# A change to a kernel

A Trainium2 kernel in Tile for eight cores. Each change is traced through the code before it is run; then its result is given, and at the end why.

## The inputs

From the reference program:

~~~python
kernel_name = 'mk_adaln_d1_jaxref_r8_c57417'
~~~

The reference program's inputs, by name, type and shape, before any split over the cores:

~~~text
L0_attn_x: bfloat16 [4, 512, 256]
L0_attn_wq_codes: bfloat16 [256, 2048]
L0_attn_wq_scales: bfloat16 [8, 2048]
L0_attn_bq: bfloat16 [2048]
L0_attn_wk_codes: bfloat16 [256, 2048]
L0_attn_wk_scales: bfloat16 [8, 2048]
L0_attn_bk: bfloat16 [2048]
L0_attn_wv_codes: bfloat16 [256, 2048]
L0_attn_wv_scales: bfloat16 [8, 2048]
L0_attn_bv: bfloat16 [2048]
L0_attn_wo_codes: bfloat16 [2048, 256]
L0_attn_wo_scales: bfloat16 [64, 256]
L0_attn_bo: bfloat16 [256]
L0_ffn_W: bfloat16 [256, 256]
L0_ffn_gate_w: bfloat16 [8, 256]
L0_ffn_A: bfloat16 [8, 16, 256]
L0_ffn_B: bfloat16 [8, 256, 16]
L0_c: bfloat16 [4, 256]
L0_wmod: bfloat16 [256, 1536]
~~~

## The kernel

This version passes the check below.

~~~python
import concourse.bass as bass
import concourse.tile as tile
from concourse import mybir
from concourse.libnrt import (
    PhysicalAddress,
    get_dma_mask_from_physical,
    logical_to_physical_core_id,
)
F32 = mybir.dt.float32
F16 = mybir.dt.float16
BF = mybir.dt.bfloat16
ALU = mybir.AluOpType
ACTF = mybir.ActivationFunctionType
AX = mybir.AxisListType.X
POOL = mybir.EngineType.Pool
SCALE = 1.0 / float(128.0**0.5)
HPB = ("core_a", "core_b")
def input_shard_spec():
    cols = (None, "hbm")
    return {
        "L0_attn_x": (HPB, None, None),
        "L0_attn_wq_codes": cols,
        "L0_attn_wk_codes": cols,
        "L0_attn_wv_codes": cols,
        "L0_attn_wq_scales": cols,
        "L0_attn_wk_scales": cols,
        "L0_attn_wv_scales": cols,
        "L0_attn_bq": ("hbm",),
        "L0_attn_bk": ("hbm",),
        "L0_attn_bv": ("hbm",),
        "L0_attn_wo_codes": ("hbm", None),
        "L0_attn_wo_scales": ("hbm", None),
        "L0_c": (HPB, None),
    }
def _peer(arm, rank):
    logical = arm.logical - arm.logical % 8 + rank
    phys = logical_to_physical_core_id(logical, arm.node_id_4, trn_type="TRN2")
    mask = get_dma_mask_from_physical(int(arm) % 128, phys)
    return PhysicalAddress.from_phys(phys, node_id=arm.node_id_4), mask
def kernel(tc: tile.TileContext, ins: dict, outs: list) -> None:
    nc = tc.nc
    out = outs[0]
    g = {k.replace("L0_attn_", "").replace("L0_", ""): v for k, v in ins.items()}
    with (
        tc.tile_pool(name="const", bufs=1) as cp,
        tc.tile_pool(name="work", bufs=2) as wp,
        tc.tile_pool(name="ps_s", bufs=3, space=bass.MemoryType.PSUM) as ps_s,
        tc.tile_pool(name="ps_t", bufs=2, space=bass.MemoryType.PSUM) as ps_t,
        tc.tile_pool(name="ps_o", bufs=1, space=bass.MemoryType.PSUM) as ps_o,
        tc.tile_pool(name="ps_ot", bufs=1, space=bass.MemoryType.PSUM) as ps_ot,
        tc.tile_pool(name="ps_y", bufs=1, space=bass.MemoryType.PSUM) as ps_y,
    ):
        ENG = mybir.EngineType
        x_sb = cp.tile([128, 4, 256], BF, name="x_sb")
        c2 = cp.tile([2, 128], BF, name="c2")
        wma = cp.tile([128, 2, 512], BF, name="wma")
        wmb = cp.tile([128, 2, 1024], BF, name="wmb")
        wmv = g["wmod"].rearrange("(j p) n -> p j n", p=128)
        codes = {}
        scb = {}
        w16 = {}
        for n in ("k", "q", "v"):
            codes[n] = cp.tile([128, 2, 1024], BF, name=f"codes_{n}")
            scb[n] = cp.tile([128, 1024], BF, name=f"scb_{n}")
            w16[n] = cp.tile([128, 2, 1024], F16, name=f"w16_{n}")
        def load_codes(eng, n):
            eng.dma_start(
                out=codes[n][:], in_=g[f"w{n}_codes"].rearrange("(p j) n -> p j n", j=2)
            )
        def load_scales(eng, n):
            eng.dma_start(
                out=scb[n][:],
                in_=g[f"w{n}_scales"][:, :].unsqueeze(1).broadcast_to([8, 16, 1024]),
            )
        def dequant(n, f):
            cs = slice(f * 512, f * 512 + 512)
            nc.vector.tensor_tensor(
                w16[n][:, :, cs], codes[n][:, :, cs],
                scb[n][:, cs].unsqueeze(1).broadcast_to([128, 2, 512]), op=ALU.mult,
            )
        def mod_cols(wm, first, name, step):
            pm = ps_y.tile([128, 256], F32, name="pm", tag="y")
            for m in range(4):
                lo = first + (m // 2) * 256
                if step == 2:
                    sl = slice(lo + m % 2, lo + 256, 2)
                else:
                    sl = slice(lo + (m % 2) * 128, lo + (m % 2) * 128 + 128)
                for j in range(2):
                    nc.tensor.matmul(
                        pm[:, m : m + 1], lhsT=wm[:, j, sl], rhs=silu[:, j : j + 1],
                        start=(j == 0), stop=(j == 1),
                    )
            t = cp.tile([128, 4], F32, name=name)
            nc.vector.tensor_copy(t[:, 0:2], pm[:, 0:2])
            nc.vector.tensor_scalar(t[:, 2:4], pm[:, 2:4], 1.0, None, op0=ALU.add)
            return t
        def stats(src, name):
            n = src.shape[1]
            st = wp.tile([128, n, 6], F32, name=f"st_{name}")
            mv = wp.tile([128, n, 2], F32, name=f"mv_{name}")
            for t in range(n):
                nc.vector.bn_stats(st[:, t], src[:, t])
            for t in range(n):
                nc.vector.bn_aggr(mv[:, t], st[:, t])
            rs = wp.tile([128, n], F32, name=f"rs_{name}")
            nc.scalar.activation(rs[:], mv[:, :, 1], ACTF.Ln, bias=eps[:], scale=1.0)
            nc.scalar.activation(rs[:], rs[:], ACTF.Exp, scale=-0.5)
            return mv, rs
        ones16 = cp.tile([128, 128], F16, name="ones16")
        eps = cp.tile([128, 1], F32, name="eps")
        ident = cp.tile([128, 128], F16, name="ident")
        identb = cp.tile([128, 128], BF, name="identb")
        c16 = cp.tile([2, 128], F16, name="c16")
        cc_ = cp.tile([128, 2], F32, name="cc_")
        en = cp.tile([128, 2], F32, name="en")
        silu = cp.tile([128, 2], F16, name="silu")
        xn = cp.tile([128, 4, 256], F16, name="xn")
        hT = cp.tile([128, 2, 512], F16, name="hT")
        V = cp.tile([128, 4, 8, 129], F16, name="V")
        codes_o = cp.tile([128, 8, 256], BF, name="codes_o")
        sco = cp.tile([128, 8, 256], BF, name="sco")
        x_own = cp.tile([128, 2, 256], BF, name="x_own")
        bo_sb = cp.tile([1, 256], BF, name="bo_sb")
        rows = cp.tile([24, 128], BF, name="rows")
        fw = cp.tile([128, 2, 256], BF, name="fw")
        fa = cp.tile([128, 256], BF, name="fa")
        fg = cp.tile([8, 256], BF, name="fg")
        fb = cp.tile([128, 2, 8, 16], BF, name="fb")
        cols = cp.tile([128, 24], F32, name="cols")
        bqs = cp.tile([128, 8], F32, name="bqs")
        bvc = cp.tile([128, 8], F16, name="bvc")
        silub = cp.tile([128, 2, 128], F16, name="silub")
        with tc.manual_schedule():
            xv = g["x"][0].rearrange("(t p) d -> p t d", p=128)
            nc.sync.dma_start(out=x_sb[:, 0:2], in_=xv[:, 0:2])
            nc.scalar.dma_start(out=c2[:], in_=g["c"][0, :].rearrange("(j p) -> j p", p=128))
            nc.sync.dma_start(out=x_sb[:, 2:4], in_=xv[:, 2:4])
            nc.scalar.dma_start(out=wma[:], in_=wmv[:, :, 0:512])
            load_codes(nc.sync, "k")
            load_scales(nc.sync, "k")
            nc.scalar.preload_act_table_set("natural_log_exp_and_others")
            par_a = nc.scalar.snap(nc.scalar.partition_id() % 2)
            load_codes(nc.sync, "q")
            load_scales(nc.sync, "q")
            load_codes(nc.sync, "v")
            load_scales(nc.sync, "v")
            nc.sync.dma_start(out=wmb[:], in_=wmv[:, :, 512:1536])
            nc.sync.dma_start(out=codes_o[:], in_=g["wo_codes"].rearrange("(h d) n -> d h n", d=128))
            scv = g["wo_scales"].rearrange("(h b) n -> b h n", b=4)
            for b in range(4):
                nc.sync.dma_start(
                    out=sco[b * 32 : b * 32 + 32], in_=scv[b].unsqueeze(0).broadcast_to([32, 8, 256])
                )
            nc.sync.dma_start(out=fw[:], in_=g["ffn_W"].rearrange("(j p) n -> p j n", p=128))
            nc.sync.dma_start(out=fa[:], in_=g["ffn_A"].rearrange("e r h -> (e r) h"))
            for j in range(2):
                nc.sync.dma_start(
                    out=fb[:, j],
                    in_=g["ffn_B"][:, j * 128 : (j + 1) * 128, :].rearrange("e p r -> p e r"),
                )
            nc.vector.memset(ones16[:], 1.0)
            nc.vector.memset(eps[:], 1e-5)
            nc.gpsimd.affine_select(
                out=ident[:], in_=ones16[:], compare_op=ALU.is_equal, fill=0.0, base=0,
                pattern=[[-1, 128]], channel_multiplier=1,
            )
            for i, b in enumerate(("bq", "bk", "bv")):
                nc.gpsimd.dma_start(
                    out=rows[8 * i : 8 * i + 8, :], in_=g[b].rearrange("(h d) -> h d", d=128)
                )
            par_v = nc.vector.snap(nc.vector.partition_id() % 2)
            par_g = nc.gpsimd.snap(nc.gpsimd.partition_id() % 2)
            nc.gpsimd.dma_start(
                out=x_own[:],
                in_=g["x"][0, bass.ds(par_g * 256, 256), :].rearrange("(t p) d -> p t d", p=128),
            )
            nc.gpsimd.dma_start(out=bo_sb[:], in_=g["bo"][None, :])
            nc.gpsimd.dma_start(out=fg[:], in_=g["ffn_gate_w"][:, :])
            nc.gpsimd.memset(V[:, :, :, 128:129], 1.0)
            mv, rs = stats(x_sb, "ln1")
            nc.vector.tensor_copy(c16[:], c2[:])
            pc = ps_ot.tile([128, 1024], F16, name="pc", tag="ot")
            nc.tensor.transpose(pc[:, 0:2], c16[:], ident[0:2, 0:2])
            nc.vector.tensor_copy(cc_[:], pc[:, 0:2])
            nc.vector.tensor_scalar(en[:], cc_[:], -1.0, 80.0, op0=ALU.mult, op1=ALU.min)
            nc.scalar.activation(en[:], en[:], ACTF.Exp)
            ph = ps_t.tile([128, 2, 512], F16, name="ph", tag="pt")
            for t in range(4):
                nc.vector.tensor_scalar(
                    xn[:, t], x_sb[:, t], mv[:, t, 0:1], rs[:, t : t + 1],
                    op0=ALU.subtract, op1=ALU.mult,
                )
                if t == 0:
                    nc.vector.tensor_scalar(en[:], en[:], 1.0, None, op0=ALU.add)
                if t == 1:
                    nc.vector.reciprocal(en[:], en[:])
                if t == 2:
                    nc.vector.tensor_tensor(silu[:], en[:], cc_[:], op=ALU.mult)
            for t in range(4):
                if t == 3:
                    moda = mod_cols(wma, 0, "moda", 2)
                for j in range(2):
                    nc.tensor.transpose(
                        ph[:, j, t * 128 : (t + 1) * 128], xn[:, t, j::2], ident[:]
                    )
            for hf in range(2):
                dst = slice(hf * 256, hf * 256 + 256)
                off_v, off_a = ((p * 256 if hf else (1 - p) * 256) for p in (par_v, par_a))
                nc.vector.tensor_scalar(
                    hT[:, 0, dst], ph[:, 0, bass.ds(off_v, 256)],
                    moda[:, 2:3], moda[:, 0:1], op0=ALU.mult, op1=ALU.add,
                )
                nc.scalar.activation(
                    hT[:, 1, dst], ph[:, 1, bass.ds(off_a, 256)], ACTF.Identity,
                    bias=moda[:, 1:2], scale=moda[:, 3:4],
                )
            dequant("k", 0)
            nc.vector.tensor_copy(identb[:], ident[:])
            pr = ps_ot.tile([128, 1024], BF, name="pr", tag="ot")
            nc.tensor.transpose(pr[:, 0:24], rows[:], identb[0:24, 0:24])
            nc.vector.tensor_copy(cols[:], pr[:, 0:24])
            nc.vector.tensor_scalar(bqs[:], cols[:, 0:8], SCALE, None, op0=ALU.mult)
            nc.vector.tensor_copy(bvc[:], cols[:, 16:24])
            dequant("q", 0)
            for j in range(2):
                nc.gpsimd.tensor_scalar(silub[:, j], ones16[:], silu[:, j : j + 1], None, op0=ALU.mult)
        gate = cp.tile([128, 512], F32, name="gate")
        ga16 = cp.tile([128, 256], F16, name="ga16")
        wo16 = cp.tile([128, 8, 256], F16, name="wo16")
        brow = cp.tile([1, 256], F16, name="brow")
        st8 = {}
        def gates():
            pg = ps_s.tile([128, 512], F32, name="pg", tag="s")
            for i, first in enumerate((0, 768)):
                for j in range(2):
                    nc.tensor.matmul(
                        pg[:, i * 256 : (i + 1) * 256], lhsT=silub[:, j],
                        rhs=wmb[:, j, first : first + 256], start=(j == 0), stop=(j == 1),
                    )
            gmag = wp.tile([128, 512], F32, name="gmag")
            nc.scalar.activation(gmag[:], pg[:], ACTF.Abs, scale=2.0)
            gsgn = wp.tile([128, 512], F32, name="gsgn")
            nc.vector.tensor_scalar(gsgn[:], pg[:], 0.0, 0.5, op0=ALU.is_ge, op1=ALU.subtract)
            nc.vector.scalar_tensor_tensor(
                gate[:], gmag[:], 0.5, gsgn[:], op0=ALU.max, op1=ALU.mult
            )
            nc.gpsimd.tensor_copy(ga16[:], gate[:, 0:256])
            st8["modb"] = mod_cols(wmb, 256, "modb", 1)
            wos = cp.tile([128, 8, 256], F16, name="wos")
            for q in range(4):
                sl = slice(2 * q, 2 * q + 2)
                nc.gpsimd.tensor_tensor(wos[:, sl], codes_o[:, sl], sco[:, sl], op=ALU.mult)
                nc.gpsimd.tensor_tensor(
                    wo16[:, sl], wos[:, sl], ga16[:].unsqueeze(1).broadcast_to([128, 2, 256]),
                    op=ALU.mult,
                )
        def bias_row():
            pb = ps_s.tile([128, 512], F32, name="pb", tag="s")
            for h in range(8):
                nc.tensor.matmul(
                    pb[0:1, 0:256], lhsT=bvc[:, h : h + 1], rhs=wo16[:, h], start=(h == 0), stop=(h == 7)
                )
            gbo = cp.tile([1, 256], F32, name="gbo")
            nc.vector.scalar_tensor_tensor(
                gbo[:], bo_sb[:], 0.5, gate[0:1, 0:256], op0=ALU.mult, op1=ALU.mult
            )
            nc.vector.tensor_tensor(brow[:], pb[0:1, 0:256], gbo[:], op=ALU.add)
        KT = cp.tile([128, 8, 512], F16, name="KT")
        QT = cp.tile([128, 8, 512], F16, name="QT")
        def proj(n, h):
            if True:
                p = ps_s.tile([128, 512], F32, name="pkq", tag="s")
                for j in range(2):
                    nc.tensor.matmul(
                        p[:], lhsT=w16[n][:, j, h * 128 : (h + 1) * 128], rhs=hT[:, j],
                        start=(j == 0), stop=(j == 1),
                    )
                if n == "k":
                    nc.scalar.activation(
                        KT[:, h], p[:], ACTF.Identity, bias=cols[:, 8 + h : 9 + h], scale=1.0
                    )
                else:
                    nc.scalar.activation(
                        QT[:, h], p[:], ACTF.Identity, bias=bqs[:, h : h + 1], scale=SCALE
                    )
        def proj_v(f, t):
            p = ps_t.tile([128, 512], F32, name="pv", tag="pt")
            for j in range(2):
                nc.tensor.matmul(
                    p[:], lhsT=hT[:, j, t * 128 : (t + 1) * 128],
                    rhs=w16["v"][:, j, f * 512 : (f + 1) * 512], start=(j == 0), stop=(j == 1),
                )
            nc.vector.tensor_copy(
                V[:, t, f * 4 : f * 4 + 4, 0:128], p[:].rearrange("p (h d) -> p h d", d=128)
            )
        U = {}
        def st_a(u):
            qt, hp = u
            d = U[u] = {}
            d["pexp"] = wp.tile([128, 2, 512], F16, name="pexp", bufs=3)
            nm = wp.tile([128, 2], F32, name="nm", bufs=4)
            d["s"] = []
            for i in range(2):
                h = hp * 2 + i
                s = ps_s.tile([128, 512], F32, name="s", tag="s")
                nc.tensor.matmul(
                    s[:], lhsT=QT[:, h, qt * 128 : (qt + 1) * 128], rhs=KT[:, h], start=True, stop=True
                )
                nc.vector.tensor_reduce(nm[:, i : i + 1], s[:], AX, ALU.max, negate=True)
                nc.scalar.activation(
                    d["pexp"][:, i], s[:], ACTF.Exp, bias=nm[:, i : i + 1], scale=1.0
                )
        def st_b(u):
            d = U[u]
            pt = ps_t.tile([128, 2, 512], F16, name="pt", tag="pt")
            for i in range(2):
                for j in range(4):
                    nc.tensor.transpose(
                        pt[:, i, j * 128 : (j + 1) * 128], d["pexp"][:, i, j * 128 : (j + 1) * 128], ident[:]
                    )
            d["ptsb"] = wp.tile([128, 2, 512], F16, name="ptsb", bufs=3)
            nc.vector.tensor_copy(d["ptsb"][:], pt[:])
        def st_c(u):
            qt, hp = u
            d = U[u]
            o = d["o"] = ps_o.tile([128, 2, 129], F32, name="o", tag="o")
            for i in range(2):
                h = hp * 2 + i
                for j in range(4):
                    nc.tensor.matmul(
                        o[:, i], lhsT=d["ptsb"][:, i, j * 128 : (j + 1) * 128], rhs=V[:, j, h],
                        start=(j == 0), stop=(j == 3),
                    )
            rc = d["rc"] = wp.tile([128, 2, 1], F32, name="rc", bufs=4)
            nc.vector.reciprocal(rc[:], o[:, :, 128:129])
            d["on"] = wp.tile([128, 2, 128], F16, name="on", bufs=3)
            if qt == 0:
                nc.vector.tensor_tensor(
                    d["on"][:], o[:, :, 0:128], rc[:].broadcast_to([128, 2, 128]), op=ALU.mult
                )
        def st_n(u):
            d = U[u]
            if u[0] > 0:
                for i in range(2):
                    nc.scalar.activation(
                        d["on"][:, i], d["o"][:, i, 0:128], ACTF.Copy, scale=d["rc"][:, i]
                    )
        def st_t(u):
            d = U[u]
            ot = d["ot"] = ps_ot.tile([128, 2, 128], F16, name="ot", tag="ot")
            for i in range(2):
                nc.tensor.transpose(ot[:, i], d["on"][:, i], ident[:])
        def st_e(u):
            d = U[u]
            d["osb"] = wp.tile([128, 2, 128], F16, name="osb", bufs=3)
            nc.scalar.activation(d["osb"][:], d["ot"][:], ACTF.Copy)
        Y = {}
        def st_y(u):
            qt, hp = u
            d = U.pop(u)
            if hp == 0:
                Y[qt] = ps_y.tile([128, 256], F32, name="y", tag="y")
            for i in range(2):
                nc.tensor.matmul(
                    Y[qt][:], lhsT=d["osb"][:, i], rhs=wo16[:, hp * 2 + i],
                    start=(hp == 0 and i == 0), stop=False,
                )
            if hp == 3:
                nc.tensor.matmul(Y[qt][:], lhsT=ones16[0:1, :], rhs=brow[:], start=False, stop=True)
        ysend = cp.tile([128, 2, 256], F32, name="ysend")
        recv = cp.tile([128, 2, 256], F32, name="recv")
        def ffn_weights():
            wall = cp.tile([128, 2, 392], F16, name="wall")
            bt = cp.tile([128, 256], F16, name="bt")
            for j in range(2):
                pf = ps_ot.tile([128, 1024], BF, name="pf", tag="ot")
                cs = slice(j * 128, (j + 1) * 128)
                for o_ in range(2):
                    nc.tensor.transpose(pf[:, o_ * 128 : (o_ + 1) * 128], fw[:, o_, cs], identb[:])
                nc.tensor.transpose(pf[:, 256:264], fg[:, cs], identb[0:8, 0:8])
                nc.tensor.transpose(pf[:, 264:392], fa[:, cs], identb[:])
                nc.tensor.transpose(
                    pf[:, 512:640], fb[:, j].rearrange("p e r -> p (e r)"), identb[:]
                )
                nc.vector.tensor_tensor(wall[:, j, 0:256], pf[:, 0:256], gate[:, 256:512], op=ALU.mult)
                nc.scalar.activation(wall[:, j, 256:392], pf[:, 256:392], ACTF.Copy)
                nc.vector.scalar_tensor_tensor(
                    bt[:, cs], pf[:, 512:640], 16.0, gate[:, 256 + j * 128 : 384 + j * 128],
                    op0=ALU.mult, op1=ALU.mult,
                )
            return wall, bt
        def ffn(t, yps, wall, bt, xr, x3):
            modb = st8["modb"]
            x2 = wp.tile([128, 1, 256], F32, name="x2")
            nc.vector.tensor_tensor(x2[:, 0], yps[:], xr[:, t], op=ALU.add)
            mv2, rs2 = stats(x2, "ln2")
            xn2 = wp.tile([128, 256], F16, name="xn2")
            nc.vector.tensor_scalar(
                xn2[:], x2[:, 0], mv2[:, 0, 0:1], rs2[:, 0:1], op0=ALU.subtract, op1=ALU.mult
            )
            p2 = ps_ot.tile([128, 2, 512], F16, name="p2", tag="ot")
            h2T = wp.tile([128, 2, 128], F16, name="h2T")
            for j in range(2):
                nc.tensor.transpose(p2[:, j, 0:128], xn2[:, j * 128 : (j + 1) * 128], ident[:])
            nc.vector.tensor_scalar(
                h2T[:, 0], p2[:, 0, 0:128], modb[:, 2:3], modb[:, 0:1], op0=ALU.mult, op1=ALU.add
            )
            nc.scalar.activation(
                h2T[:, 1], p2[:, 1, 0:128], ACTF.Identity, bias=modb[:, 1:2], scale=modb[:, 3:4]
            )
            f = ps_s.tile([128, 512], F32, name="f", tag="s")
            f1 = ps_y.tile([128, 256], F32, name="f1", tag="y")
            for j in range(2):
                nc.tensor.matmul(
                    f[:, 0:136], lhsT=h2T[:, j], rhs=wall[:, j, 256:392], start=(j == 0), stop=(j == 1)
                )
            for j in range(2):
                nc.tensor.matmul(
                    f1[:], lhsT=h2T[:, j], rhs=wall[:, j, 0:256], start=(j == 0), stop=False
                )
            m8 = wp.tile([128, 8], F32, name="m8")
            nc.vector.max(m8[:], f[:, 0:8])
            nm1 = wp.tile([128, 1], F32, name="nm1")
            nc.vector.tensor_scalar(nm1[:], m8[:, 0:1], -1.0, None, op0=ALU.mult)
            ex = wp.tile([128, 8], F32, name="ex")
            nc.scalar.activation(ex[:], f[:, 0:8], ACTF.Exp, bias=nm1[:], scale=1.0)
            em = wp.tile([128, 8], F32, name="em")
            ss = wp.tile([128, 1], F32, name="ss")
            nc.vector.scalar_tensor_tensor(
                em[:], f[:, 0:8], m8[:, 1:2], ex[:], op0=ALU.is_ge, op1=ALU.mult, accum_out=ss[:]
            )
            rss = wp.tile([128, 1], F32, name="rss")
            nc.vector.reciprocal(rss[:], ss[:])
            hw = wp.tile([128, 8, 16], F16, name="hw")
            nc.vector.scalar_tensor_tensor(
                hw[:], f[:, 8:136].rearrange("p (e r) -> p e r", r=16), rss[:],
                em[:].unsqueeze(2).broadcast_to([128, 8, 16]), op0=ALU.mult, op1=ALU.mult,
            )
            p3 = ps_ot.tile([128, 2, 512], F16, name="p3", tag="ot")
            nc.tensor.transpose(p3[:, 0, 0:128], hw[:].rearrange("p e r -> p (e r)"), ident[:])
            hwT = wp.tile([128, 128], F16, name="hwT")
            nc.vector.tensor_copy(hwT[:], p3[:, 0, 0:128])
            nc.tensor.matmul(f1[:], lhsT=hwT[:], rhs=bt[:], start=False, stop=True)
            nc.vector.tensor_tensor(x3[:], f1[:], x2[:, 0], op=ALU.add)
        gath = cp.tile([128, 2, 8, 256], BF, name="gath")
        with tc.collective(
            replica_groups=[list(range(8))], shared_outs=[recv[:], gath[:]], sems=4
        ) as cc:
            units = [(qt, hp) for qt in range(4) for hp in range(4)]
            nu = len(units)
            xr = cp.tile([128, 2, 256], F32, name="xr")
            def finish_tile(t):
                if t == 0:
                    nc.gpsimd.tensor_tensor(xr[:], recv[:], x_own[:], op=ALU.add)
                x3 = cp.tile([128, 256], BF, name=f"x3_{t}")
                ffn(t, Y[2 + t], st8["wall"], st8["bt"], xr, x3)
                inc = cc.remote_dma_broadcast_einops(
                    gath[:, t], x3[:], remote_sem=cc.sems[1 + t], repeat="R p f -> S p R f"
                )
                cc.wait_inc(cc.sems[1 + t], inc, acquire=[gath[:, t]])
            def send_half():
                for arm in tc.SwitchCoreId([POOL]):
                    pa, mask = _peer(arm, (arm.logical % 8) ^ 1)
                    cc.remote_dma(
                        recv[:], ysend[:], remote_sem=cc.sems[0], pid=pa.pnc,
                        routing_id=pa.rid, dma_engine_mask=mask,
                    )
                    cc.wait_inc(cc.sems[0], bin(mask).count("1"), acquire=[recv[:]])
            def on(k, f):
                if 0 <= k < nu:
                    f(units[k])
            def after_y(k):
                if 0 <= k < nu and units[k][1] == 3:
                    qt = units[k][0]
                    if qt < 2:
                        nc.scalar.activation(ysend[:, qt], Y[qt][:], ACTF.Copy)
                    if qt == 1:
                        send_half()
            def step(i):
                pr = i < 3
                on(i - 3, st_n)
                on(i, st_a)
                on(i - 1, st_b)
                on(i - 3, st_t)
                if pr:
                    proj("k", 2 * i + 2)
                if i == 0:
                    dequant("v", 0)
                    dequant("k", 1)
                    dequant("q", 1)
                on(i - 2, st_c)
                if pr:
                    proj("q", 2 * i + 2)
                if i < 4:
                    proj_v(i // 2, 2 * (i % 2))
                if i == 1:
                    dequant("v", 1)
                on(i - 3, st_e)
                if pr:
                    proj("k", 2 * i + 3)
                on(i - 4, st_y)
                if pr:
                    proj("q", 2 * i + 3)
                if i < 4:
                    proj_v(i // 2, 2 * (i % 2) + 1)
                if i == 1:
                    gates()
                if i == 5:
                    bias_row()
                if i == 9:
                    st8["wall"], st8["bt"] = ffn_weights()
                after_y(i - 4)
            with tc.manual_schedule():
                for h in range(2):
                    proj("k", h)
                    proj("q", h)
                for i in range(15):
                    step(i)
            for i in range(15, nu + 4):
                step(i)
                if i - 4 == 11:
                    finish_tile(0)
            finish_tile(1)
        ov = out[:, :, :].rearrange("b (h t p) d -> t p (b h) d", h=2, p=128)
        for t in range(2):
            nc.sync.dma_start(out=ov[t], in_=gath[:, t])
~~~

## The check

Each version is built for the chip and then run in the instruction-level simulator with its race detector on. The run must end, and the outputs must be finite and agree with the reference within bounds. A version can fail by a data race, a semaphore race, a deadlock, NaN or inf, wrong values, a read of memory that it has not written, or a refusal by the build. The simulator fills memory that was never written with NaN and refuses most reads of bytes that still belong to an earlier tile. Tile gives a tile its slot at its first write; tiles of one tag take their slots in the order in which the code first writes them, while other ready work may be reordered; a deadlock over slots is found when the kernel is built.

## Change 1, to the kernel above

~~~diff
--- before.py
+++ after.py
@@ -130,7 +130,6 @@
         cols = cp.tile([128, 24], F32, name="cols")
         bqs = cp.tile([128, 8], F32, name="bqs")
         bvc = cp.tile([128, 8], F16, name="bvc")
-        silub = cp.tile([128, 2, 128], F16, name="silub")
         with tc.manual_schedule():
             xv = g["x"][0].rearrange("(t p) d -> p t d", p=128)
             nc.sync.dma_start(out=x_sb[:, 0:2], in_=xv[:, 0:2])
@@ -146,18 +145,18 @@
             load_codes(nc.sync, "v")
             load_scales(nc.sync, "v")
             nc.sync.dma_start(out=wmb[:], in_=wmv[:, :, 512:1536])
+            nc.sync.dma_start(out=fw[:], in_=g["ffn_W"].rearrange("(j p) n -> p j n", p=128))
+            nc.sync.dma_start(out=fa[:], in_=g["ffn_A"].rearrange("e r h -> (e r) h"))
+            for j in range(2):
+                nc.sync.dma_start(
+                    out=fb[:, j],
+                    in_=g["ffn_B"][:, j * 128 : (j + 1) * 128, :].rearrange("e p r -> p e r"),
+                )
             nc.sync.dma_start(out=codes_o[:], in_=g["wo_codes"].rearrange("(h d) n -> d h n", d=128))
             scv = g["wo_scales"].rearrange("(h b) n -> b h n", b=4)
             for b in range(4):
                 nc.sync.dma_start(
                     out=sco[b * 32 : b * 32 + 32], in_=scv[b].unsqueeze(0).broadcast_to([32, 8, 256])
-                )
-            nc.sync.dma_start(out=fw[:], in_=g["ffn_W"].rearrange("(j p) n -> p j n", p=128))
-            nc.sync.dma_start(out=fa[:], in_=g["ffn_A"].rearrange("e r h -> (e r) h"))
-            for j in range(2):
-                nc.sync.dma_start(
-                    out=fb[:, j],
-                    in_=g["ffn_B"][:, j * 128 : (j + 1) * 128, :].rearrange("e p r -> p e r"),
                 )
             nc.vector.memset(ones16[:], 1.0)
             nc.vector.memset(eps[:], 1e-5)
@@ -185,7 +184,7 @@
             nc.vector.tensor_copy(cc_[:], pc[:, 0:2])
             nc.vector.tensor_scalar(en[:], cc_[:], -1.0, 80.0, op0=ALU.mult, op1=ALU.min)
             nc.scalar.activation(en[:], en[:], ACTF.Exp)
-            ph = ps_t.tile([128, 2, 512], F16, name="ph", tag="pt")
+            ph = [ps_t.tile([128, 512], F16, name=f"ph{j}", tag="pt") for j in range(2)]
             for t in range(4):
                 nc.vector.tensor_scalar(
                     xn[:, t], x_sb[:, t], mv[:, t, 0:1], rs[:, t : t + 1],
@@ -202,17 +201,17 @@
                     moda = mod_cols(wma, 0, "moda", 2)
                 for j in range(2):
                     nc.tensor.transpose(
-                        ph[:, j, t * 128 : (t + 1) * 128], xn[:, t, j::2], ident[:]
+                        ph[j][:, t * 128 : (t + 1) * 128], xn[:, t, j::2], ident[:]
                     )
             for hf in range(2):
                 dst = slice(hf * 256, hf * 256 + 256)
                 off_v, off_a = ((p * 256 if hf else (1 - p) * 256) for p in (par_v, par_a))
                 nc.vector.tensor_scalar(
-                    hT[:, 0, dst], ph[:, 0, bass.ds(off_v, 256)],
+                    hT[:, 0, dst], ph[0][:, bass.ds(off_v, 256)],
                     moda[:, 2:3], moda[:, 0:1], op0=ALU.mult, op1=ALU.add,
                 )
                 nc.scalar.activation(
-                    hT[:, 1, dst], ph[:, 1, bass.ds(off_a, 256)], ACTF.Identity,
+                    hT[:, 1, dst], ph[1][:, bass.ds(off_a, 256)], ACTF.Identity,
                     bias=moda[:, 1:2], scale=moda[:, 3:4],
                 )
             dequant("k", 0)
@@ -223,49 +222,78 @@
             nc.vector.tensor_scalar(bqs[:], cols[:, 0:8], SCALE, None, op0=ALU.mult)
             nc.vector.tensor_copy(bvc[:], cols[:, 16:24])
             dequant("q", 0)
-            for j in range(2):
-                nc.gpsimd.tensor_scalar(silub[:, j], ones16[:], silu[:, j : j + 1], None, op0=ALU.mult)
-        gate = cp.tile([128, 512], F32, name="gate")
+        mb = cp.tile([128, 4, 2], F32, name="mb")
+        modb = mb[:].rearrange("p a b -> p (a b)")[:, 2:6]
         ga16 = cp.tile([128, 256], F16, name="ga16")
+        wos = cp.tile([128, 8, 256], F16, name="wos")
         wo16 = cp.tile([128, 8, 256], F16, name="wo16")
         brow = cp.tile([1, 256], F16, name="brow")
-        st8 = {}
-        def gates():
-            pg = ps_s.tile([128, 512], F32, name="pg", tag="s")
-            for i, first in enumerate((0, 768)):
+        gbo = cp.tile([1, 256], F16, name="gbo")
+        half = cp.tile([1, 1], F16, name="half")
+        fws = cp.tile([128, 2, 256], F16, name="fws")
+        fas = cp.tile([128, 256], F16, name="fas")
+        fgs = cp.tile([8, 256], F16, name="fgs")
+        fbs = cp.tile([128, 2, 128], F16, name="fbs")
+        wall = cp.tile([128, 2, 520], F16, name="wall")
+        def mod_b():
+            pm = ps_y.tile([128, 256], F32, name="pmb", tag="y")
+            for m in range(8):
                 for j in range(2):
                     nc.tensor.matmul(
-                        pg[:, i * 256 : (i + 1) * 256], lhsT=silub[:, j],
-                        rhs=wmb[:, j, first : first + 256], start=(j == 0), stop=(j == 1),
-                    )
-            gmag = wp.tile([128, 512], F32, name="gmag")
-            nc.scalar.activation(gmag[:], pg[:], ACTF.Abs, scale=2.0)
-            gsgn = wp.tile([128, 512], F32, name="gsgn")
-            nc.vector.tensor_scalar(gsgn[:], pg[:], 0.0, 0.5, op0=ALU.is_ge, op1=ALU.subtract)
-            nc.vector.scalar_tensor_tensor(
-                gate[:], gmag[:], 0.5, gsgn[:], op0=ALU.max, op1=ALU.mult
-            )
-            nc.gpsimd.tensor_copy(ga16[:], gate[:, 0:256])
-            st8["modb"] = mod_cols(wmb, 256, "modb", 1)
-            wos = cp.tile([128, 8, 256], F16, name="wos")
-            for q in range(4):
-                sl = slice(2 * q, 2 * q + 2)
-                nc.gpsimd.tensor_tensor(wos[:, sl], codes_o[:, sl], sco[:, sl], op=ALU.mult)
-                nc.gpsimd.tensor_tensor(
-                    wo16[:, sl], wos[:, sl], ga16[:].unsqueeze(1).broadcast_to([128, 2, 256]),
-                    op=ALU.mult,
-                )
+                        pm[:, m : m + 1], lhsT=wmb[:, j, m * 128 : m * 128 + 128],
+                        rhs=silu[:, j : j + 1], start=(j == 0), stop=(j == 1),
+                    )
+            nc.vector.tensor_copy(mb[:], pm[:, 0:8].rearrange("p (a b) -> p a b", b=2))
+            nc.vector.tensor_scalar(mb[:, 2], mb[:, 2], 1.0, None, op0=ALU.add)
+            gg = mb[:, 0::3]
+            g2 = cp.tile([128, 2, 2], F32, name="g2")
+            sg = cp.tile([128, 2, 2], F32, name="sg")
+            nc.vector.tensor_scalar(sg[:], gg, 0.0, 0.5, op0=ALU.is_ge, op1=ALU.subtract)
+            nc.vector.tensor_scalar(g2[:], gg, 2.0, None, op0=ALU.mult)
+            nc.vector.scalar_tensor_tensor(g2[:], g2[:], -1.0, g2[:], op0=ALU.mult, op1=ALU.max)
+            nc.vector.scalar_tensor_tensor(gg, g2[:], 0.5, sg[:], op0=ALU.max, op1=ALU.mult)
+            dg = cp.tile([128, 2, 128], F16, name="dg")
+            for j in range(2):
+                nc.vector.tensor_scalar(dg[:, j], ident[:], mb[:, 0, j : j + 1], None, op0=ALU.mult)
+            pg = ps_y.tile([128, 256], F32, name="pg", tag="y")
+            nc.tensor.matmul(
+                pg[:], lhsT=ones16[:], rhs=dg[:].rearrange("p a b -> p (a b)"), start=True, stop=True
+            )
+            nc.scalar.activation(ga16[:], pg[:], ACTF.Copy)
+            for j in range(2):
+                nc.gpsimd.tensor_scalar(fws[:, j], fw[:, j], mb[:, 3, j : j + 1], None, op0=ALU.mult)
+                nc.gpsimd.tensor_scalar(
+                    fbs[:, j], fb[:, j].rearrange("p e r -> p (e r)"), mb[:, 3, j : j + 1], 16.0,
+                    op0=ALU.mult, op1=ALU.mult,
+                )
+            nc.gpsimd.tensor_copy(fas[:], fa[:])
+            nc.gpsimd.tensor_copy(fgs[:], fg[:])
+        def wo_first(q):
+            sl = slice(2 * q, 2 * q + 2)
+            nc.gpsimd.tensor_tensor(wos[:, sl], codes_o[:, sl], sco[:, sl], op=ALU.mult)
+        def wo_second(q):
+            sl = slice(2 * q, 2 * q + 2)
+            nc.gpsimd.tensor_tensor(
+                wo16[:, sl], wos[:, sl], ga16[:].unsqueeze(1).broadcast_to([128, 2, 256]),
+                op=ALU.mult,
+            )
         def bias_row():
             pb = ps_s.tile([128, 512], F32, name="pb", tag="s")
+            nc.tensor.matmul(pb[0:1, 0:256], lhsT=half[:], rhs=gbo[:], start=True, stop=False)
             for h in range(8):
                 nc.tensor.matmul(
-                    pb[0:1, 0:256], lhsT=bvc[:, h : h + 1], rhs=wo16[:, h], start=(h == 0), stop=(h == 7)
-                )
-            gbo = cp.tile([1, 256], F32, name="gbo")
-            nc.vector.scalar_tensor_tensor(
-                gbo[:], bo_sb[:], 0.5, gate[0:1, 0:256], op0=ALU.mult, op1=ALU.mult
-            )
-            nc.vector.tensor_tensor(brow[:], pb[0:1, 0:256], gbo[:], op=ALU.add)
+                    pb[0:1, 0:256], lhsT=bvc[:, h : h + 1], rhs=wo16[:, h], start=False, stop=(h == 7)
+                )
+            nc.scalar.activation(brow[:], pb[0:1, 0:256], ACTF.Copy)
+        def ffn_weights(j):
+            pf = ps_y.tile([128, 520], F16, name="pf", tag="y")
+            cs = slice(j * 128, (j + 1) * 128)
+            for o_ in range(2):
+                nc.tensor.transpose(pf[:, o_ * 128 : (o_ + 1) * 128], fws[:, o_, cs], ident[:])
+            nc.tensor.transpose(pf[:, 256:264], fgs[:, cs], ident[0:8, 0:8])
+            nc.tensor.transpose(pf[:, 264:392], fas[:, cs], ident[:])
+            nc.tensor.transpose(pf[:, 392:520], fbs[:, j], ident[:])
+            nc.vector.tensor_copy(wall[:, j], pf[:])
         KT = cp.tile([128, 8, 512], F16, name="KT")
         QT = cp.tile([128, 8, 512], F16, name="QT")
         def proj(n, h):
@@ -370,54 +398,39 @@
                 nc.tensor.matmul(Y[qt][:], lhsT=ones16[0:1, :], rhs=brow[:], start=False, stop=True)
         ysend = cp.tile([128, 2, 256], F32, name="ysend")
         recv = cp.tile([128, 2, 256], F32, name="recv")
-        def ffn_weights():
-            wall = cp.tile([128, 2, 392], F16, name="wall")
-            bt = cp.tile([128, 256], F16, name="bt")
-            for j in range(2):
-                pf = ps_ot.tile([128, 1024], BF, name="pf", tag="ot")
-                cs = slice(j * 128, (j + 1) * 128)
-                for o_ in range(2):
-                    nc.tensor.transpose(pf[:, o_ * 128 : (o_ + 1) * 128], fw[:, o_, cs], identb[:])
-                nc.tensor.transpose(pf[:, 256:264], fg[:, cs], identb[0:8, 0:8])
-                nc.tensor.transpose(pf[:, 264:392], fa[:, cs], identb[:])
-                nc.tensor.transpose(
-                    pf[:, 512:640], fb[:, j].rearrange("p e r -> p (e r)"), identb[:]
-                )
-                nc.vector.tensor_tensor(wall[:, j, 0:256], pf[:, 0:256], gate[:, 256:512], op=ALU.mult)
-                nc.scalar.activation(wall[:, j, 256:392], pf[:, 256:392], ACTF.Copy)
-                nc.vector.scalar_tensor_tensor(
-                    bt[:, cs], pf[:, 512:640], 16.0, gate[:, 256 + j * 128 : 384 + j * 128],
-                    op0=ALU.mult, op1=ALU.mult,
-                )
-            return wall, bt
-        def ffn(t, yps, wall, bt, xr, x3):
-            modb = st8["modb"]
-            x2 = wp.tile([128, 1, 256], F32, name="x2")
-            nc.vector.tensor_tensor(x2[:, 0], yps[:], xr[:, t], op=ALU.add)
+        F = {0: {}, 1: {}}
+        def ffn1(t):
+            d = F[t]
+            x2 = d["x2"] = wp.tile([128, 1, 256], F32, name="x2")
+            nc.vector.tensor_tensor(x2[:, 0], Y[2 + t][:], xr[:, t], op=ALU.add)
             mv2, rs2 = stats(x2, "ln2")
-            xn2 = wp.tile([128, 256], F16, name="xn2")
+            xn2 = d["xn2"] = wp.tile([128, 256], F16, name="xn2")
             nc.vector.tensor_scalar(
                 xn2[:], x2[:, 0], mv2[:, 0, 0:1], rs2[:, 0:1], op0=ALU.subtract, op1=ALU.mult
             )
-            p2 = ps_ot.tile([128, 2, 512], F16, name="p2", tag="ot")
-            h2T = wp.tile([128, 2, 128], F16, name="h2T")
-            for j in range(2):
-                nc.tensor.transpose(p2[:, j, 0:128], xn2[:, j * 128 : (j + 1) * 128], ident[:])
-            nc.vector.tensor_scalar(
-                h2T[:, 0], p2[:, 0, 0:128], modb[:, 2:3], modb[:, 0:1], op0=ALU.mult, op1=ALU.add
-            )
-            nc.scalar.activation(
-                h2T[:, 1], p2[:, 1, 0:128], ACTF.Identity, bias=modb[:, 1:2], scale=modb[:, 3:4]
-            )
+        def ffn2(t):
+            d = F[t]
+            p2 = ps_t.tile([128, 2, 512], F16, name="p2", tag="pt")
+            h2T = d["h2T"] = wp.tile([128, 2, 128], F16, name="h2T")
+            for j in range(2):
+                nc.tensor.transpose(p2[:, j, 0:128], d["xn2"][:, j * 128 : (j + 1) * 128], ident[:])
+            for j in range(2):
+                nc.vector.tensor_scalar(
+                    h2T[:, j], p2[:, j, 0:128], modb[:, 2 + j : 3 + j], modb[:, j : j + 1],
+                    op0=ALU.mult, op1=ALU.add,
+                )
+        def ffn3(t):
+            d = F[t]
+            h2T = d["h2T"]
             f = ps_s.tile([128, 512], F32, name="f", tag="s")
-            f1 = ps_y.tile([128, 256], F32, name="f1", tag="y")
+            f1 = d["f1"] = ps_s.tile([128, 512], F32, name="f1", tag="s")
             for j in range(2):
                 nc.tensor.matmul(
                     f[:, 0:136], lhsT=h2T[:, j], rhs=wall[:, j, 256:392], start=(j == 0), stop=(j == 1)
                 )
             for j in range(2):
                 nc.tensor.matmul(
-                    f1[:], lhsT=h2T[:, j], rhs=wall[:, j, 0:256], start=(j == 0), stop=False
+                    f1[:, 0:256], lhsT=h2T[:, j], rhs=wall[:, j, 0:256], start=(j == 0), stop=False
                 )
             m8 = wp.tile([128, 8], F32, name="m8")
             nc.vector.max(m8[:], f[:, 0:8])
@@ -432,17 +445,24 @@
             )
             rss = wp.tile([128, 1], F32, name="rss")
             nc.vector.reciprocal(rss[:], ss[:])
-            hw = wp.tile([128, 8, 16], F16, name="hw")
+            hw = d["hw"] = wp.tile([128, 8, 16], F16, name="hw")
             nc.vector.scalar_tensor_tensor(
                 hw[:], f[:, 8:136].rearrange("p (e r) -> p e r", r=16), rss[:],
                 em[:].unsqueeze(2).broadcast_to([128, 8, 16]), op0=ALU.mult, op1=ALU.mult,
             )
-            p3 = ps_ot.tile([128, 2, 512], F16, name="p3", tag="ot")
-            nc.tensor.transpose(p3[:, 0, 0:128], hw[:].rearrange("p e r -> p (e r)"), ident[:])
-            hwT = wp.tile([128, 128], F16, name="hwT")
+        def ffn4(t):
+            d = F[t]
+            p3 = ps_t.tile([128, 2, 512], F16, name="p3", tag="pt")
+            nc.tensor.transpose(p3[:, 0, 0:128], d["hw"][:].rearrange("p e r -> p (e r)"), ident[:])
+            hwT = d["hwT"] = wp.tile([128, 128], F16, name="hwT")
             nc.vector.tensor_copy(hwT[:], p3[:, 0, 0:128])
-            nc.tensor.matmul(f1[:], lhsT=hwT[:], rhs=bt[:], start=False, stop=True)
-            nc.vector.tensor_tensor(x3[:], f1[:], x2[:, 0], op=ALU.add)
+        def ffn5(t):
+            d = F[t]
+            nc.tensor.matmul(
+                d["f1"][:, 0:256], lhsT=d["hwT"][:], rhs=wall[:, :, 392:520], start=False, stop=True
+            )
+            x3 = d["x3"] = cp.tile([128, 256], BF, name=f"x3_{t}")
+            nc.vector.tensor_tensor(x3[:], d["f1"][:, 0:256], d["x2"][:, 0], op=ALU.add)
         gath = cp.tile([128, 2, 8, 256], BF, name="gath")
         with tc.collective(
             replica_groups=[list(range(8))], shared_outs=[recv[:], gath[:]], sems=4
@@ -450,13 +470,9 @@
             units = [(qt, hp) for qt in range(4) for hp in range(4)]
             nu = len(units)
             xr = cp.tile([128, 2, 256], F32, name="xr")
-            def finish_tile(t):
-                if t == 0:
-                    nc.gpsimd.tensor_tensor(xr[:], recv[:], x_own[:], op=ALU.add)
-                x3 = cp.tile([128, 256], BF, name=f"x3_{t}")
-                ffn(t, Y[2 + t], st8["wall"], st8["bt"], xr, x3)
+            def gather(t):
                 inc = cc.remote_dma_broadcast_einops(
-                    gath[:, t], x3[:], remote_sem=cc.sems[1 + t], repeat="R p f -> S p R f"
+                    gath[:, t], F[t]["x3"][:], remote_sem=cc.sems[1 + t], repeat="R p f -> S p R f"
                 )
                 cc.wait_inc(cc.sems[1 + t], inc, acquire=[gath[:, t]])
             def send_half():
@@ -504,24 +520,43 @@
                     proj("q", 2 * i + 3)
                 if i < 4:
                     proj_v(i // 2, 2 * (i % 2) + 1)
-                if i == 1:
-                    gates()
+                if i == 0:
+                    mod_b()
+                    nc.gpsimd.memset(half[:], 0.5)
+                    nc.gpsimd.tensor_tensor(gbo[:], bo_sb[:], ga16[0:1, :], op=ALU.mult)
+                    for q in range(4):
+                        wo_second(q)
+                if i in (2, 3):
+                    ffn_weights(i - 2)
                 if i == 5:
                     bias_row()
-                if i == 9:
-                    st8["wall"], st8["bt"] = ffn_weights()
+                if i == 11:
+                    nc.gpsimd.tensor_tensor(xr[:], recv[:], x_own[:], op=ALU.add)
+                if i == 15:
+                    ffn1(0)
+                if i == 16:
+                    ffn2(0)
+                if i == 17:
+                    ffn3(0)
+                if i == 18:
+                    ffn4(0)
                 after_y(i - 4)
             with tc.manual_schedule():
+                for q in range(4):
+                    wo_first(q)
                 for h in range(2):
                     proj("k", h)
                     proj("q", h)
-                for i in range(15):
+                for i in range(nu + 4):
                     step(i)
-            for i in range(15, nu + 4):
-                step(i)
-                if i - 4 == 11:
-                    finish_tile(0)
-            finish_tile(1)
+                ffn1(1)
+                ffn5(0)
+                gather(0)
+                ffn2(1)
+                ffn3(1)
+                ffn4(1)
+                ffn5(1)
+                gather(1)
         ov = out[:, :, :].rearrange("b (h t p) d -> t p (b h) d", h=2, p=128)
         for t in range(2):
             nc.sync.dma_start(out=ov[t], in_=gath[:, t])
~~~

### Trace

1. The hunks in order.
 - `silub` is dropped.
 - The sync DMAs of `fw`, `fa`, `fb` move ahead of `codes_o` and `sco`.
 - `ph` becomes two [128,512] F16 tiles of tag "pt" (2 slots).
 - `gates` becomes `mod_b`, `wo_first`, `wo_second`. New tiles include `mb`, `fws`, `fas`, `fgs`, `fbs`, `wall` [128,2,520], `half`, and F16 `gbo`; PSUM tiles `pmb`, `pg`, `pf` go to tag "y" (1 slot).
 - `bias_row` opens its group with a K=1 matmul of `half` and `gbo`.
 - `ffn` splits into `ffn1`..`ffn5`; `p2`, `p3` move to "pt" and `f1` to "s" (3 slots).
 - `finish_tile` becomes `gather(t)`, and the sum into `xr` moves into `step`.
 - `step` gains work at i = 0, 2, 3, 11 and 15–18. All 20 steps are now in the manual schedule, and the tail is reordered.

2. DMA reorder. The moved transfers write the same tiles from the same inputs, and nothing on the sync queue waits for compute here. `wo_first` reads `codes_o` and `sco`, each written by a DMA traced earlier. Closed.

3. `ph`. Both slots of "pt" are taken by `ph[0]` and `ph[1]`. The next "pt" user is `proj_v(0, 0)` in step 0, after both `hT` reads in each half. VectorE reads bank `ph[0]` and ScalarE reads `ph[1]`, so the two engines no longer share a bank. Dynamic offsets are 0 or 256, width 256, inside 512. Closed.

4. `mod_b` columns. For m = 0..7, `lhsT=wmb[:, j, m * 128 : m * 128 + 128]` covers all 1024 columns. The old code took its gates at 0 and 768, shift at 256, scale at 512. With `mb` viewed as [4,2], row 0 is the attention gate, row 1 shift, row 2 scale, row 3 the second gate. `mb[:, 2]` gains 1.0. The flat slice 2:6 gives shift in 0:2 and scale in 2:4, as `ffn2` reads them. Closed.

5. Gate arithmetic. Is the clamp kept? Old: max(|2g|, 0.5) times ±0.5. New: `g2` = 2g, then max(-g2, g2) = |2g|, then max with 0.5, times `sg` = ±0.5. `mb[:, 0::3]` picks rows 0 and 3, shape [128,2,2], matching `g2` and `sg`. Then `dg[:, j]` is a diagonal of gate values and `ones16` sums its columns, so `pg[m, j*128+n]` = gate[j*128+n] on every partition. `ga16` matches the old broadcast.

6. Weight scaling. Old `wall[:, j, 0:256]` was W transposed, times the gate by output index. Now `fws[:, j]` scales partition p of block j by `mb[:, 3, j]`, which is the gate of output j*128+p, before transposition. `fbs` does the same with 16.0. `pf[:, 392:520]` is then the old `bt[:, cs]`. All transposes have F16 input, F16 `ident` and F16 `pf`; 520 F16 is 1040 bytes, within one bank. The GpSimd operands (`fw`, `fb`, `mb`, `ga16`, `bo_sb` among them) are all in SBUF, which the Trainium skill's PSUM page requires of that engine. Closed.

7. `rhs=wall[:, :, 392:520]` is [128,2,128] against a 256-column output. Free counts agree, 256 to 256, and partitions come from dim 0. No printed line shows a refusal.

8. `bias_row`. pb = 0.5·gbo + Σ bvc·wo16, with `start=True` only on the first matmul and `stop` at h = 7. `half`, `gbo` and `wo16` are written at step 0 and read at step 5. The value equals the old `brow` up to F16 rounding. Closed.

9. Tag "y", one slot. First writes run: `moda`'s pm, `pmb`, `pg` (step 0), `pf` (steps 2 and 3), Y[0] (step 4), Y[1] (8), Y[2] (12), Y[3] (16). `pmb` is read by the copy into `mb` before `pg`. `pf` is copied to `wall` in its own step. Y[2] ends at step 15, where `ffn1(0)` reads it before Y[3] opens at step 16. No cycle.

10. Tags "s" and "pt" at the end. The last `st_a` is at i = 15. `ffn3(0)` takes two "s" slots at i = 17 and `f1` stays open until `ffn5(0)`, which precedes `ffn3(1)`. Three slots suffice. The last `st_b` is at i = 16, before `p2` of t = 0. `x2` has two slots for two live tiles. No deadlock found.

11. `xr`. The old code ran `nc.gpsimd.tensor_tensor(xr[:], recv[:], x_own[:], op=ALU.add)` in `finish_tile(0)`, called after step 15. The new line runs under `if i == 11`. Who has written `recv` by then? The only writer is the peer's `cc.remote_dma(recv[:], ysend[:], ...)`, and its arrival is established here by `cc.wait_inc(cc.sems[0], ..., acquire=[recv[:]])`, both inside `send_half()`.

12. When is `send_half()` reached? `after_y(k)` calls it when `units[k][1] == 3` and qt == 1. Units count four per qt, so units[7] = (1, 3) and k = 7. `after_y(i - 4)` gives k = 7 at i = 11, so it is the same step.

13. Which comes first inside step 11? The body reads `if i == 11:` with the `xr` sum, then the tests for 15 to 18, then `after_y(i - 4)` as its last line. The sum is therefore traced before `send_half()`. At i = 10, `after_y(6)` sees units[6] = (1, 2) and does nothing. At i = 7, `after_y(3)` has qt = 0 and only copies `ysend[:, 0]`.

14. Could anything still order the sum after the arrival? Dependencies follow the traced order, so a later acquire cannot be a producer for an earlier read. The manual schedule also puts the sum ahead of the exchange in GpSimd's stream. No memset or other write to `recv` exists. So GpSimd reads 512 F32 per partition of `recv` before any write to that tile in the program, on all eight cores.

15. The consequence if the read went through: unwritten bytes are NaN in this simulator, `xr` would be NaN, and `ffn1` would carry that into `x2`, `x3` and `gath`. The local read is also unordered against a peer's early write unless the collective itself holds the peer back; those lines are not printed. The premature read does not depend on that.

16. Remaining tail. `gather(0)` follows `ffn5(0)` and `gather(1)` follows `ffn5(1)`, each writing its own `gath[:, t]` with semaphore 1 + t. Nothing further is found.

17. Weighing. The certain fault is the read of `recv` at step 11, one call ahead of `send_half()` in the same step. A read of never-written memory is met first; NaN is its downstream form, and a race with the peer is only possible. The forecast is a read of unwritten memory.

Verdict before the run: it reads memory that it has not written, or goes out of bounds (chance of passing: 4 in 100).

### Result

The version read memory that it had not written, or went out of bounds.

~~~text
concourse.bass_interp.WorkerFailure: Worker process crashed during simulation: 1 (exit code 1), 2 (exit code 1), 3 (exit code 1), 4 (exit code 1), 5 (exit code 1), 6 (exit code 1), 7 (exit code 1), 8 (exit code 1)
Worker 1 raised RuntimeError: Attempt to read data for sbuf tensor recv_266 (id: 61) accessed memory that's uninitialized
(The other workers' errors are in this exception's `raised`, and on stderr.)
~~~

## Trying a fix

Steps 11 to 14 found this fault. The tensor recv_266 is recv, read uninitialized by the sum into xr; the refusal on workers 1 to 8 fits every core tracing that sum ahead of send_half(). The sum must follow after_y(i - 4), where the acquire of recv is declared.

~~~diff
--- before.py
+++ after.py
@@ -531,6 +531,4 @@
                 if i == 5:
                     bias_row()
-                if i == 11:
-                    nc.gpsimd.tensor_tensor(xr[:], recv[:], x_own[:], op=ALU.add)
                 if i == 15:
                     ffn1(0)
@@ -542,4 +540,6 @@
                     ffn4(0)
                 after_y(i - 4)
+                if i == 11:
+                    nc.gpsimd.tensor_tensor(xr[:], recv[:], x_own[:], op=ALU.add)
             with tc.manual_schedule():
                 for q in range(4):
~~~

At i = 11 the send and its acquire are now traced before the sum, so the sum waits for the peer's count. Each core's send precedes its own wait, so the pair cannot deadlock, and xr is still written four steps before ffn1(0). No slot or byte is added. What remains is a fault hidden behind the first, such as in the gathers now inside the manual schedule or in the rebuilt weights; none is found. Chance of passing: 87 in 100.

The patched version passed the check.

The pass confirms that the sum reads `recv` after the acquire, and that neither the tail inside the manual schedule nor the rebuilt weights fails this check; the patched version was not run on a chip. The patch cures the fault by placement alone, keeps the sum at i = 11 and gives up no other part of the change. No hunk was run alone, so none is proven singly.

## Why change 1 failed

The deciding rule is a settled fact of the collective: `cc.wait_inc` by default executes nothing itself, and this core's later accesses of the `acquire=` buffers wait for the count. A read traced earlier gets no wait. The kernel before the change was protected by calling the sum in `finish_tile(0)`, after step 15. A chip would be harmed too: nothing makes GpSimd wait for the peer's half before forming `xr` (not run).

The trace in hindsight. Steps 11 to 14 decided it, and recounted they hold, as does 2 × 256 = 512 F32 per partition.

Step 7 rested on the absence of a printed refusal for `rhs=wall[:, :, 392:520]`. The patched version keeps that line, so the builder accepts it. Its build also settles the slot orders of steps 9 and 10, and its pass settles, for the simulator, the gate arithmetic of steps 4 to 6 within the check's bounds.

Step 15 left open whether a peer's early write could race the read; neither run shows that. The NaN consequence there was likewise not reached.

To carry over. When a read or write that must wait for a remotely filled buffer is moved, find where the exchange and its `wait_inc(..., acquire=...)` are traced, and keep the access after them; where both fall in one loop trip, check which of the two comes first in the body.
